# A change to a kernel

A Trainium2 kernel in Tile. Each change is traced through the code before it is run; then its result is given, and at the end why.

## The inputs

From the reference program:

~~~python
kernel_name = 'mk_pixart_resid_d2_seqx_r8_7837e1'
~~~

The reference program's inputs, by name, type and shape:

~~~text
x: float32 [16, 128, 128]
cond_1024: float32 [16, 128]
ctx_1024: float32 [16, 77, 128]
L0_xcond_attn1_wq: float32 [128, 1024]
L0_xcond_attn1_wk: float32 [128, 1024]
L0_xcond_attn1_wv: float32 [128, 1024]
L0_xcond_attn1_wo: float32 [1024, 128]
L0_xcond_attn1_bo: float32 [128]
L0_xcond_attn2_wq: float32 [128, 1024]
L0_xcond_attn2_wk: float32 [128, 1024]
L0_xcond_attn2_wv: float32 [128, 1024]
L0_xcond_attn2_wo: float32 [1024, 128]
L0_xcond_attn2_bo: float32 [128]
L0_xcond_ff_w1: float32 [128, 1024]
L0_xcond_ff_b1: float32 [1024]
L0_xcond_ff_w2: float32 [512, 128]
L0_xcond_ff_b2: float32 [128]
L0_xcond_norm1_w: float32 [128, 256]
L0_xcond_norm1_b: float32 [256]
L0_xcond_norm2_w: float32 [128, 256]
L0_xcond_norm2_b: float32 [256]
L0_xcond_norm3_w: float32 [128, 256]
L0_xcond_norm3_b: float32 [256]
L0_ffn_sg: float32 [352, 128]
L0_ffn_su: float32 [352, 128]
L0_ffn_sd: float32 [128, 352]
L0_ffn_rg: float32 [7, 352, 128]
L0_ffn_ru: float32 [7, 352, 128]
L0_ffn_rd: float32 [7, 128, 352]
L0_ffn_wr: float32 [7, 128]
L0_ffn_rb: float32 [7]
L1_xcond_q_mu: float32 [1, 1, 128]
L1_xcond_q_logsig: float32 [1, 1, 128]
L1_xcond_lnkv_g: float32 [128]
L1_xcond_lnkv_b: float32 [128]
L1_xcond_lnq_g: float32 [128]
L1_xcond_lnq_b: float32 [128]
L1_xcond_lnm_g: float32 [128]
L1_xcond_lnm_b: float32 [128]
L1_xcond_lnp_g: float32 [128]
L1_xcond_lnp_b: float32 [128]
L1_xcond_wk: float32 [128, 128]
L1_xcond_bk: float32 [128]
L1_xcond_wv: float32 [128, 128]
L1_xcond_bv: float32 [128]
L1_xcond_wq: float32 [128, 128]
L1_xcond_bq: float32 [128]
L1_xcond_wu: float32 [128, 128]
L1_xcond_bu: float32 [128]
L1_xcond_w1: float32 [128, 128]
L1_xcond_b1: float32 [128]
L1_xcond_w2: float32 [128, 128]
L1_xcond_b2: float32 [128]
L1_ffn_w_gate: float32 [128, 8]
L1_ffn_b_gate: float32 [8]
L1_ffn_W1: float32 [8, 128, 512]
L1_ffn_b1: float32 [8, 512]
L1_ffn_W2: float32 [8, 512, 128]
L1_ffn_b2: float32 [8, 128]
~~~

## The kernel

This version passes the check below.

~~~python
import math
from contextlib import ExitStack
import concourse.bass as bass
import concourse.tile as tile
from concourse import mybir
from concourse._compat import with_exitstack
from concourse.ap import dram_disjoint_views
from concourse.masks import make_identity
F32 = mybir.dt.float32
I32 = mybir.dt.int32
AF = mybir.ActivationFunctionType
ALU = mybir.AluOpType
AX = mybir.AxisListType
PSUM = bass.MemoryType.PSUM
P = 128
B = 16
D = 128
NC = 77
H = 16
DH = 64
EX0 = 8
I0 = 352
EX1 = 8
M1 = 512
T_SLOTS = 3
LN_EPS = 1e-5
HB = B // 2
WT = 1156
IP = 384
def n_tiles(pairs, ne):
    return (pairs + ne * (P - 1)) // P
C_NORM = 0
C_FFB1 = 6
C_LNKV, C_LNQ, C_LNM = 14, 16, 18
C_BK, C_BV, C_BQ, C_B1S = 20, 21, 22, 23
N_COLS = 24
(R_BO1, R_BO2, R_FFB2, R_QMU, R_QLS, R_LNPG, R_LNPB, R_BU, R_B2S) = range(9)
R_COND = 9
R_SMALL = 25
N_ROWS = 25 * 128 + 23
@with_exitstack
def pixart_kernel(
    ctx: ExitStack,
    tc: tile.TileContext,
    x: bass.AP,
    ctx_tok: bass.AP,
    ctx_feat: bass.AP,
    cond_t: bass.AP,
    cols: bass.AP,
    rows: bass.AP,
    norm_w: bass.AP,
    attn_w: bass.AP,
    glu_w: bass.AP,
    moe0_w: bass.AP,
    slot_w: bass.AP,
    moe1_w: bass.AP,
    gate_w: bass.AP,
    out: bass.AP,
):
    nc = tc.nc
    V, S, G, PE = nc.vector, nc.scalar, nc.gpsimd, nc.tensor
    const = ctx.enter_context(tc.tile_pool(name="const", bufs=1))
    sm = ctx.enter_context(tc.tile_pool(name="sm", bufs=6))
    zp = ctx.enter_context(tc.tile_pool(name="zp", bufs=2))
    att_ctx = ExitStack()
    psS = att_ctx.enter_context(tc.tile_pool(name="psS", bufs=2, space=PSUM))
    psT = att_ctx.enter_context(tc.tile_pool(name="psT", bufs=2, space=PSUM))
    psM = att_ctx.enter_context(tc.tile_pool(name="psM", bufs=2, space=PSUM))
    x0 = const.tile([P, B, D], F32, name="x0")
    r = const.tile([P, B, D], F32, name="r")
    cols_sb = const.tile([P, N_COLS], F32, name="cols_sb")
    condT = const.tile([P, B], F32, name="condT")
    normw = const.tile([P, 6, D], F32, name="normw")
    ctxT = const.tile([P, B * NC], F32, name="ctxT")
    brow = const.tile([P, 9, D], F32, name="brow")
    srow = const.tile([P, 23], F32, name="srow")
    gluw = const.tile([P, 12, D], F32, name="gluw")
    slotw = const.tile([P, 6, D], F32, name="slotw")
    gatew = const.tile([P, 15], F32, name="gatew")
    wsh = const.tile([P, 3 * IP], F32, name="wsh")
    xr = x.rearrange("b s d -> s b d")
    dma = nc.sync.dma_start
    wpool = att_ctx.enter_context(tc.tile_pool(name="w", bufs=4))
    def load_w(src, n, name):
        t = wpool.tile([P, n], F32, name=name, tag="w")
        dma(out=t, in_=src)
        return t
    dma(out=x0[:, 0:2, :], in_=xr[:, 0:2, :])
    dma(out=cols_sb, in_=cols)
    dma(out=condT, in_=cond_t)
    dma(out=normw, in_=norm_w.rearrange("p (k d) -> p k d", d=D))
    w_att = [load_w(attn_w[0], 2048, "wa0"), load_w(attn_w[1], 2048, "wa1")]
    dma(out=brow, in_=rows[0, 0 : 9 * D].partition_broadcast(P).rearrange("p (k d) -> p k d", d=D))
    dma(out=srow, in_=rows[0, R_SMALL * D : N_ROWS].partition_broadcast(P))
    for b in range(2, B, 2):
        dma(out=x0[:, b : b + 2, :], in_=xr[:, b : b + 2, :])
    dma(out=ctxT, in_=ctx_feat)
    w_att += [load_w(attn_w[2], 2048, "wa2"), load_w(attn_w[3], 2048, "wa3")]
    dma(out=gluw, in_=glu_w.rearrange("p (k d) -> p k d", d=D))
    dma(out=gatew, in_=gate_w)
    dma(out=wsh, in_=moe0_w[0:P, :])
    dma(out=slotw, in_=slot_w.rearrange("p (k d) -> p k d", d=D))
    dram = ctx.enter_context(tc.tile_pool(name="dram", bufs=1, space=bass.MemoryType.DRAM))
    zero_sb = zp.tile([P, 4, D], F32, name="zero_sb", tag="z")
    G.memset(zero_sb, 0.0)
    def scratch(nm, nt):
        z = dram.tile([nt * P, D], F32, name=f"sorted_z{nm}")
        y = dram.tile([nt * P, D], F32, name=f"sorted_y{nm}")
        for j in range(0, nt, 4):
            n = min(4, nt - j)
            dma(out=z[j * P : (j + n) * P, :].rearrange("(k p) d -> p k d", p=P), in_=zero_sb[:, :n, :])
        return z, y
    ident = const.tile([P, P], F32, name="ident")
    make_identity(nc, ident)
    def col(i, p=P):
        return cols_sb[:p, i : i + 1]
    ada_sc = const.tile([P, 3, B], F32, name="ada_sc")
    ada_sh = const.tile([P, 3, B], F32, name="ada_sh")
    for k in range(3):
        pe = psM.tile([P, 2, B], F32, name=f"ada{k}", tag="mm")
        for j in range(2):
            PE.matmul(pe[:, j, :], lhsT=normw[:, 2 * k + j, :], rhs=condT, start=True, stop=True)
        V.tensor_scalar(ada_sc[:, k, :], pe[:, 0, :], col(C_NORM + 2 * k), 1.0, ALU.add, ALU.add)
        V.tensor_scalar(ada_sh[:, k, :], pe[:, 1, :], col(C_NORM + 2 * k + 1), None, ALU.add)
    mhalf = const.tile([P, B], F32, name="mhalf")
    G.memset(mhalf, -0.5)
    def rsqrt(v, p, n, nm):
        y = sm.tile([P, B], F32, name=f"y{nm}", tag="y")[:p, :n]
        G.tensor_tensor(y, v, mhalf[:p, :n], ALU.pow)
        return y
    def ln_stats(src, p, n, nm):
        st = sm.tile([P, B, 6], F32, name=f"st{nm}", tag="st")[:p, :n, :]
        for i in range(n):
            V.bn_stats(st[:, i, :], src[:, i, :])
        me, qe, mo, qo = (st[:, :, k] for k in (1, 2, 4, 5))
        dm = sm.tile([P, B], F32, name=f"dm{nm}", tag="dm")[:p, :n]
        mean = sm.tile([P, B], F32, name=f"mv{nm}", tag="mv")[:p, :n]
        q = sm.tile([P, B], F32, name=f"qq{nm}", tag="qq")[:p, :n]
        V.tensor_tensor(dm, me, mo, ALU.subtract)
        V.scalar_tensor_tensor(q, qe, D * LN_EPS, qo, ALU.add, ALU.add)
        V.scalar_tensor_tensor(dm, dm, 0.25, dm, ALU.mult, ALU.mult)
        V.scalar_tensor_tensor(q, q, 1.0 / D, dm, ALU.mult, ALU.add)
        rs = rsqrt(q, p, n, nm)
        V.tensor_tensor(mean, me, mo, ALU.add)
        V.tensor_scalar(mean, mean, 0.5, None, ALU.mult)
        return rs, mean
    def normalize(dst, src, rs, mean, n):
        for i in range(n):
            V.tensor_scalar(
                dst[:, i, :], src[:, i, :], mean[:, i : i + 1], rs[:, i : i + 1], ALU.subtract, ALU.mult
            )
    t_tag = "t"
    def transpose_n(z, p, n, nm):
        t = psT.tile([P, 4, P], F32, name=f"t{nm}", tag=t_tag)
        for i in range(n):
            PE.transpose(t[:, i, :p], z[:, i, :], ident[:p, :p])
        return t
    def row_add(ap, k, n):
        G.tensor_tensor(ap, ap, brow[:, k, :].unsqueeze(1).to_broadcast([P, n, D]), ALU.add)
    GB = 2
    GT = GB * P
    def attn_prologue(g, ap_):
        ph, gi = divmod(g, B // GB)
        b0 = gi * GB
        rg = r[:, b0 : b0 + GB, :]
        z = zp.tile([P, 4, D], F32, name=f"za{g}", tag="z")
        if ph == 0:
            xg = x0[:, b0 : b0 + GB, :]
            rs, mean = ln_stats(xg, P, GB, f"i{g}")
            normalize(rg, xg, rs, mean, GB)
        rs, mean = ln_stats(rg, P, GB, f"j{g}")
        normalize(z, rg, rs, mean, GB)
        row_add(rg, R_BO1 if ph == 0 else R_BO2, GB)
        t = transpose_n(z, P, GB, f"a{g}")
        hT = zp.tile([P, 512], F32, name=f"ha{g}", tag="h")
        for i in range(GB):
            b = b0 + i
            S.activation(
                hT[:, i * P : (i + 1) * P], t[:, i, :], AF.Identity,
                bias=ada_sh[:, ph, b : b + 1], scale=ada_sc[:, ph, b : b + 1],
            )
        hT = hT[:, :GT]
        nk = P if ph == 0 else NC
        kvT = hT if ph == 0 else ctxT[:, b0 * NC : (b0 + GB) * NC]
        wqk, wvo = w_att[2 * ph], w_att[2 * ph + 1]
        qT = ap_.tile([P, 8, GT], F32, name=f"q{g}", tag="q")
        kT = ap_.tile([P, 8, GT], F32, name=f"k{g}", tag="k")
        v = ap_.tile([P, GB, H, DH], F32, name=f"v{g}", tag="v")
        for dst, src, w0, n in ((qT, hT, 0, GT), (kT, kvT, 1024, GB * nk)):
            for c in range(0, 8, 2):
                pq = psM.tile([P, 2, 256], F32, name=f"pq{g}_{w0}_{c}", tag="mm")
                for j in range(2):
                    w = w0 + (c + j) * P
                    PE.matmul(pq[:, j, :n], lhsT=wqk[:, w : w + P], rhs=src, start=True, stop=True)
                S.copy(dst[:, c : c + 2, :n], pq[:, :, :n])
        for i in range(GB):
            for hh in range(2):
                pv = psM.tile([P, 8, DH], F32, name=f"pv{g}_{i}_{hh}", tag="mm")
                PE.matmul(
                    pv[:nk].rearrange("p h d -> p (h d)"), lhsT=kvT[:, i * nk : (i + 1) * nk],
                    rhs=wvo[:, hh * 512 : (hh + 1) * 512], start=True, stop=True,
                )
                S.copy(v[:nk, i, hh * 8 : (hh + 1) * 8, :], pv[:nk])
        return dict(ph=ph, b0=b0, nk=nk, qT=qT, kT=kT, v=v, wo=wvo, g=g)
    def scores(st, i, hg, ap_):
        nk, nm = st["nk"], f"{st['g']}_{i}_{hg}"
        ps = psS.tile([P, 2, 512], F32, name=f"s{nm}", tag="s")
        for j in range(4):
            for par in range(2):
                h0, c = par * DH, 4 * hg + j
                PE.matmul(
                    ps[:, par, j * nk : (j + 1) * nk],
                    lhsT=st["qT"][h0 : h0 + DH, c, i * P : (i + 1) * P],
                    rhs=st["kT"][h0 : h0 + DH, c, i * nk : (i + 1) * nk],
                    start=True, stop=True,
                )
        pv = ps[:, :, : 4 * nk].rearrange("p a (j k) -> p a j k", k=nk)
        mx = sm.tile([P, 2, 4], F32, name=f"mx{nm}", tag="mx")
        V.tensor_reduce(mx, pv, AX.X, ALU.max)
        e = ap_.tile([P, 2, 4, P], F32, name=f"e{nm}", tag="e", bufs=4)[:, :, :, :nk]
        V.tensor_tensor(e, pv, mx.unsqueeze(3).to_broadcast([P, 2, 4, nk]), ALU.subtract)
        S.activation(e, e, AF.Exp, scale=1.0 / math.sqrt(DH))
        ri = sm.tile([P, 2, 4], F32, name=f"ri{nm}", tag="ri")
        V.tensor_reduce(ri, e, AX.X, ALU.add)
        V.reciprocal(ri, ri)
        G.tensor_tensor(e, e, ri.unsqueeze(3).to_broadcast([P, 2, 4, nk]), ALU.mult)
        return e
    def attend_t(st, i, hg, e, ap_):
        nk, nm = st["nk"], f"{st['g']}_{i}_{hg}"
        eT = ap_.tile([P, 2, 4, P], F32, name=f"eT{nm}", tag="eT", bufs=3)
        for par in range(2):
            t = psT.tile([P, 4, P], F32, name=f"te{nm}_{par}", tag="t")
            for j in range(4):
                PE.transpose(t[:nk, j, :], e[:, par, j, :], ident)
            (S.copy if par == 0 else V.tensor_copy)(eT[:nk, par], t[:nk])
        return eT
    def attend_v(st, i, hg, eT, oT):
        nk, nm = st["nk"], f"{st['g']}_{i}_{hg}"
        po = psM.tile([P, 4, P], F32, name=f"po{nm}", tag="mm")
        for j in range(4):
            for par in range(2):
                PE.matmul(
                    po[par * DH : (par + 1) * DH, j, :], lhsT=st["v"][:nk, i, 8 * hg + 2 * j + par, :],
                    rhs=eT[:nk, par, j, :], start=True, stop=True,
                )
        (S.copy if hg == 0 else V.tensor_copy)(oT[:, 4 * hg : 4 * hg + 4, :], po)
    def attn_project(st, i, oT):
        b = st["b0"] + i
        y = psM.tile([P, D], F32, name=f"ya{st['g']}_{i}", tag="mm")
        for c in range(8):
            PE.matmul(
                y, lhsT=oT[:, c, :], rhs=st["wo"][:, 1024 + c * D : 1024 + (c + 1) * D],
                start=(c == 0), stop=(c == 7),
            )
        V.tensor_tensor(r[:, b, :], y, r[:, b, :], ALU.add)
    def norm_t(g, nm):
        rg = r[:, 4 * g : 4 * g + 4, :]
        rs, mean = ln_stats(rg, P, 4, nm)
        z = zp.tile([P, 4, D], F32, name=f"z{nm}", tag="z")
        normalize(z, rg, rs, mean, 4)
        return transpose_n(z, P, 4, nm)
    def glu_prologue(g):
        t = norm_t(g, f"gl{g}")
        hT = zp.tile([P, 512], F32, name=f"hg{g}", tag="h")
        for i in range(4):
            b = 4 * g + i
            V.tensor_scalar(
                hT[:, i * P : (i + 1) * P], t[:, i, :], ada_sc[:, 2, b : b + 1], ada_sh[:, 2, b : b + 1],
                ALU.mult, ALU.add,
            )
        rg = r[:, 4 * g : 4 * g + 4, :]
        row_add(rg, R_FFB2, 4)
        G.tensor_tensor(rg, rg, x0[:, 4 * g : 4 * g + 4, :], ALU.add)
        return hT
    def token_major(y, lhs, rhs, n):
        for t in range(4):
            for c in range(n):
                PE.matmul(
                    y[:, t, :], lhsT=lhs(c)[:, t * P : (t + 1) * P], rhs=rhs(c),
                    start=(c == 0), stop=(c == n - 1),
                )
    NG = 2 * B // GB
    ap_ = att_ctx.enter_context(tc.tile_pool(name="att", bufs=2))
    if True:
        units = [(g, i) for g in range(NG) for i in range(GB)]
        states = {0: attn_prologue(0, ap_)}
        e_next = [scores(states[0], 0, hg, ap_) for hg in range(2)]
        late = None
        glu_h = {}
        for n, (g, i) in enumerate(units):
            if i == 0:
                if g + 1 < NG:
                    states[g + 1] = attn_prologue(g + 1, ap_)
                else:
                    glu_h[0] = glu_prologue(0)
            e = e_next
            if n + 1 < len(units):
                g1, i1 = units[n + 1]
                e_next = [scores(states[g1], i1, hg, ap_) for hg in range(2)]
            oT = ap_.tile([P, 8, P], F32, name=f"oT{g}_{i}", tag="oT")
            eT = [attend_t(states[g], i, hg, e[hg], ap_) for hg in range(2)]
            if late:
                attn_project(*late)
            for hg in range(2):
                attend_v(states[g], i, hg, eT[hg], oT)
            late = (states[g], i, oT)
        attn_project(*late)
    att_ctx.close()
    psS = ctx.enter_context(tc.tile_pool(name="psS2", bufs=2, space=PSUM))
    psX = ctx.enter_context(tc.tile_pool(name="psX", bufs=2, space=PSUM))
    psT = psM = ctx.enter_context(tc.tile_pool(name="psL", bufs=2, space=PSUM))
    t_tag = "mm"
    ph = ctx.enter_context(tc.tile_pool(name="ph", bufs=2))
    wt = ctx.enter_context(tc.tile_pool(name="wt", bufs=6))
    rt = ctx.enter_context(tc.tile_pool(name="rt", bufs=1))
    slp = ctx.enter_context(tc.tile_pool(name="slp", bufs=1))
    ctxn = slp.tile([NC, B, D], F32, name="ctxn")
    dma(out=ctxn, in_=ctx_tok.rearrange("b n d -> n b d"))
    cb = slp.tile([P, B, D], F32, name="cb")
    dma(
        out=cb,
        in_=rows[0, R_COND * D : (R_COND + B) * D].partition_broadcast(P).rearrange("p (b d) -> p b d", d=D),
    )
    def glu_body(g, hT):
        u = ph.tile([P, 4, 512], F32, name=f"u{g}", tag="act")
        for c in range(4):
            ps = psS.tile([P, 2, 512], F32, name=f"glu{g}_{c}", tag="s")
            for j in range(2):
                PE.matmul(ps[:, j, :], lhsT=gluw[:, 4 * j + c, :], rhs=hT, start=True, stop=True)
            ge = ph.tile([P, 512], F32, name=f"ge{g}_{c}", tag="gate")
            S.activation(ge, ps[:, 1, :], AF.Gelu, bias=col(C_FFB1 + 4 + c))
            V.scalar_tensor_tensor(u[:, c, :], ps[:, 0, :], col(C_FFB1 + c), ge, ALU.add, ALU.mult)
        y = psX.tile([P, 4, D], F32, name=f"yg{g}", tag="x")
        token_major(y, lambda c: u[:, c, :], lambda c: gluw[:, 8 + c, :], 4)
        rg = r[:, 4 * g : 4 * g + 4, :]
        V.tensor_tensor(rg, y, rg, ALU.add)
    def one_hot_max(lg, ne, nm, oh):
        m = sm.tile([P, 4], F32, name=f"m{nm}", tag="mmax")
        V.tensor_reduce(m, lg, AX.X, ALU.max)
        V.tensor_tensor(oh, lg, m.unsqueeze(2).to_broadcast([P, 4, ne]), ALU.is_equal)
        desc = srow[:, 23 - ne : 23].unsqueeze(1).to_broadcast([P, 4, ne])
        V.tensor_tensor(oh, oh, desc, ALU.mult)
        f = sm.tile([P, 4], F32, name=f"f{nm}", tag="fmax")
        V.tensor_reduce(f, oh, AX.X, ALU.max)
        V.tensor_tensor(oh, oh, f.unsqueeze(2).to_broadcast([P, 4, ne]), ALU.is_equal)
        return m
    def router(g, zT, w0, ne, bias0, nm):
        pl = psM.tile([P, 4, 8], F32, name=f"pl{nm}", tag="mm")
        for t in range(4):
            PE.matmul(pl[:, t, :ne], lhsT=zT[:, t * P : (t + 1) * P], rhs=gatew[:, w0 : w0 + ne], start=True, stop=True)
        lg = sm.tile([P, 4, 8], F32, name=f"lg{nm}", tag="lg")[:, :, :ne]
        V.tensor_tensor(lg, pl[:, :, :ne], srow[:, bias0 : bias0 + ne].unsqueeze(1).to_broadcast([P, 4, ne]), ALU.add)
        return lg
    before = rt.tile([P, P], F32, name="before")
    G.memset(before, 1.0)
    G.affine_select(
        out=before, in_=before, compare_op=ALU.is_gt, fill=0.0, base=0, pattern=[[1, P]], channel_multiplier=-1
    )
    ones = rt.tile([P, P], F32, name="ones")
    G.memset(ones, 1.0)
    NTM = n_tiles(2 * HB * P, EX0 - 1)
    tile0 = rt.tile([P, NTM], F32, name="tile0")
    G.iota(tile0, pattern=[[P, NTM]], base=0, channel_multiplier=0, allow_small_or_imprecise_dtypes=True)
    w_issue = []
    class Routed:
        def __init__(self, nm, half, ne, nk, w, w0):
            self.nm, self.b0, self.ne, self.nk, self.w, self.w0 = nm, half * HB, ne, nk, w, w0
            self.nt = n_tiles(nk * HB * P, ne)
            self.sz, self.sy = scratch(nm, self.nt)
            self.z = rt.tile([P, HB, D], F32, name=f"z{nm}", tag="z", bufs=2)
            self.oh = rt.tile([P, nk, HB, ne], F32, name=f"oh{nm}", tag="oh", bufs=2)
            self.any = rt.tile([P, HB + 1, ne], F32, name=f"any{nm}", tag="any", bufs=2)
            self.cum = rt.tile([P, HB + 1, ne], F32, name=f"cum{nm}", tag="cum", bufs=2)
            self.wk = rt.tile([P, nk, HB], F32, name=f"wk{nm}", tag="wk", bufs=2)
            V.memset(self.any[:, HB, :], 0.0)
            V.memset(self.cum[:, 0, :], 0.0)
        def group(self, i):
            return slice(4 * i, 4 * i + 4)
        def normed(self, i, nm):
            g = self.b0 // 4 + i
            rg = r[:, 4 * g : 4 * g + 4, :]
            rs, mean = ln_stats(rg, P, 4, nm)
            z = self.z[:, self.group(i), :]
            normalize(z, rg, rs, mean, 4)
            t = transpose_n(z, P, 4, nm)
            zT = rt.tile([P, 512], F32, name=f"zT{nm}", tag="zT", bufs=2)
            S.copy(zT, t.rearrange("p a b -> p (a b)"))
            return zT
        def count(self, i):
            for b in range(4 * i, 4 * i + 4):
                V.tensor_tensor(self.cum[:, b + 1, :], self.cum[:, b, :], self.any[:, b, :], ALU.add)
        def sort(self):
            nm, ne, nk, nt = self.nm, self.ne, self.nk, self.nt
            pr = psM.tile([P, HB + 1, ne], F32, name=f"rank{nm}", tag="mm")
            PE.matmul(pr, lhsT=before, rhs=self.any, start=True, stop=False)
            PE.matmul(pr, lhsT=ones, rhs=self.cum, start=False, stop=True)
            ci = rt.tile([P, ne], I32, name=f"ci{nm}", tag="ci")
            V.tensor_scalar(ci, pr[:, HB, :], float(P - 1), None, ALU.add)
            V.tensor_scalar(ci, ci, 7, 7, ALU.logical_shift_right, ALU.logical_shift_left)
            sc = [rt.tile([P, 16], F32, name=f"sc{nm}{k}", tag=f"sc{k}") for k in range(4)]
            for t in sc:
                V.memset(t[:, :8], 0.0)
            V.tensor_copy(sc[0][:, 8 : 8 + ne], ci)
            for k in range(3):
                V.tensor_tensor(
                    sc[k + 1][:, 8 : 8 + ne], sc[k][:, 8 : 8 + ne], sc[k][:, 8 - (1 << k) : 8 + ne - (1 << k)], ALU.add
                )
            ends, starts = sc[3][:, 8 : 8 + ne], sc[3][:, 7 : 7 + ne]
            past = rt.tile([P, NTM, 8], F32, name=f"past{nm}", tag="past")[:1, :nt, :ne]
            V.tensor_tensor(
                past, tile0[:1, :nt].unsqueeze(2).to_broadcast([1, nt, ne]),
                ends[:1].unsqueeze(1).to_broadcast([1, nt, ne]), ALU.is_ge,
            )
            te = rt.tile([1, NTM], F32, name=f"te{nm}", tag="te")[:, :nt]
            V.tensor_reduce(te, past, AX.X, ALU.add)
            self.row = rt.tile([1, NTM], I32, name=f"row{nm}", tag="row", bufs=2)[:, :nt]
            V.tensor_scalar(te, te, float(ne - 1), float(P), ALU.min, ALU.mult)
            V.tensor_scalar(self.row, te, float(self.w0), None, ALU.add)
            at = rt.tile([P, HB, ne], F32, name=f"at{nm}", tag="at")
            V.tensor_tensor(at, pr[:, :HB, :], starts.unsqueeze(1).to_broadcast([P, HB, ne]), ALU.add)
            V.tensor_tensor(self.oh, self.oh, at.unsqueeze(1).to_broadcast([P, nk, HB, ne]), ALU.mult)
            sl = rt.tile([P, nk, HB], F32, name=f"sl{nm}", tag="sl")
            V.tensor_reduce(sl, self.oh, AX.X, ALU.add)
            self.slot = rt.tile([P, nk * HB], I32, name=f"slot{nm}", tag="slot", bufs=2)
            V.tensor_copy(self.slot, sl.rearrange("p k b -> p (k b)"))
            self.ws = []
        def weights(self):
            j = len(self.ws)
            if j == self.nt:
                return
            w = wt.tile([P, WT], F32, name=f"w{self.nm}{j}", tag="w")
            with tc.issue_after(w_issue[-1]) if w_issue else ExitStack():
                row = nc.sync.value_load(
                    self.row[0:1, j : j + 1], min_val=self.w0, max_val=self.w0 + (self.ne - 1) * P
                )
                w_issue.append(dma(out=w[:, : self.w.shape[1]], in_=self.w[bass.ds(row, P), :]).ins)
            self.ws.append(w)
        def scatter(self):
            for _ in range(5):
                self.weights()
            views = dram_disjoint_views(self.sz, self.nk * HB)
            for n in range(self.nk * HB):
                G.indirect_dma_start(
                    out=views[n], out_offset=bass.IndirectOffsetOnAxis(ap=self.slot[:, n : n + 1], axis=0),
                    in_=self.z[:, n % HB, :], in_offset=None,
                )
        def tiles(self, up, down):
            zs = {}
            nxt = None
            for j in range(self.nt + 1):
                a = nxt
                if j < self.nt:
                    if j % 4 == 0:
                        n = min(4, self.nt - j)
                        zs = rt.tile([P, 4, D], F32, name=f"zs{self.nm}{j}", tag="zs", bufs=3)
                        dma(
                            out=zs[:, :n, :],
                            in_=self.sz[j * P : (j + n) * P, :].rearrange("(k p) d -> p k d", p=P),
                        )
                    t = psX.tile([P, P], F32, name=f"tn{self.nm}{j}", tag="x")
                    PE.transpose(t, zs[:, j % 4, :], ident)
                    zT = ph.tile([P, P], F32, name=f"zTn{self.nm}{j}", tag="zTn")
                    S.copy(zT, t)
                    nxt = up(self.ws[j], zT, f"{self.nm}{j}")
                if j > 0:
                    y = psX.tile([P, D], F32, name=f"yn{self.nm}{j}", tag="x")
                    ys = ph.tile([P, D], F32, name=f"ys{self.nm}{j}", tag="ysn", bufs=4)
                    down(self.ws[j - 1], a, y, ys)
                    self.weights()
                    nc.scalar.dma_start(out=self.sy[(j - 1) * P : j * P, :], in_=ys)
        def combine(self, i):
            for b in range(4 * i, 4 * i + 4):
                for k in range(self.nk):
                    yb = ph.tile([P, D], F32, name=f"yg{self.nm}{b}_{k}", tag="ygn", bufs=4)
                    n = k * HB + b
                    G.indirect_dma_start(
                        out=yb, out_offset=None, in_=self.sy,
                        in_offset=bass.IndirectOffsetOnAxis(ap=self.slot[:, n : n + 1], axis=0),
                    )
                    rb = r[:, self.b0 + b, :]
                    V.scalar_tensor_tensor(rb, yb, self.wk[:, k, b : b + 1], rb, ALU.mult, ALU.add)
    def moe0_route(R, i):
        nm, gs = f"{R.nm}{i}", R.group(i)
        zT = R.normed(i, nm)
        ne = EX0 - 1
        lg = router(nm, zT, 0, ne, 0, nm)
        m1 = one_hot_max(lg, ne, f"a{nm}", R.oh[:, 0, gs, :])
        oh1, oh2 = R.oh[:, 0, gs, :], R.oh[:, 1, gs, :]
        lg2 = sm.tile([P, 4, 8], F32, name=f"lg2{nm}", tag="lg2")[:, :, :ne]
        V.scalar_tensor_tensor(lg2, oh1, -3e38, lg, ALU.mult, ALU.add)
        m2 = one_hot_max(lg2, ne, f"b{nm}", oh2)
        V.tensor_tensor(R.any[:, gs, :], oh1, oh2, ALU.add)
        R.count(i)
        th = sm.tile([P, 4], F32, name=f"th{nm}", tag="th")
        V.tensor_tensor(th, m1, m2, ALU.subtract)
        S.activation(th, th, AF.Tanh, scale=0.5)
        V.tensor_scalar(R.wk[:, 0, gs], th, 0.5, 0.5, ALU.mult, ALU.add)
        V.tensor_scalar(R.wk[:, 1, gs], th, -0.5, 0.5, ALU.mult, ALU.add)
        return zT
    def silu_gate(a, gate, up, nm, n):
        th = ph.tile([P, 512], F32, name=f"th{nm}", tag="gate")[:, :n]
        S.activation(th, gate, AF.Tanh, scale=0.5)
        gs = ph.tile([P, 512], F32, name=f"gs{nm}", tag="gate2")[:, :n]
        V.scalar_tensor_tensor(gs, th, 1.0, gate, ALU.add, ALU.mult)
        V.scalar_tensor_tensor(a, gs, 0.5, up, ALU.mult, ALU.mult)
    def moe0_shared(R, i, zT):
        g = R.b0 // 4 + i
        a = ph.tile([P, 3, 512], F32, name=f"ma{g}", tag="act")
        for c in range(3):
            ps = psS.tile([P, 2, 512], F32, name=f"gu{g}_{c}", tag="s")
            for j in range(2):
                w = j * IP + c * P
                PE.matmul(ps[:, j, :], lhsT=wsh[:, w : w + P], rhs=zT, start=True, stop=True)
            silu_gate(a[:, c, :], ps[:, 0, :], ps[:, 1, :], f"s{g}_{c}", 512)
        y = psX.tile([P, 4, D], F32, name=f"ym{g}", tag="x")
        token_major(y, lambda c: a[:, c, :], lambda c: wsh[:, 2 * IP + c * D : 2 * IP + (c + 1) * D], 3)
        rg = r[:, 4 * g : 4 * g + 4, :]
        V.tensor_tensor(rg, y, rg, ALU.add)
    def moe0_up(w, zT, nm):
        hp = psS.tile([P, 2, 512], F32, name=f"gu{nm}", tag="s")
        for j in range(2):
            for c in range(3):
                k = j * IP + c * P
                PE.matmul(hp[:, j, c * P : (c + 1) * P], lhsT=w[:, k : k + P], rhs=zT, start=True, stop=True)
        a = ph.tile([P, IP], F32, name=f"a{nm}", tag="acts")
        silu_gate(a, hp[:, 0, :IP], hp[:, 1, :IP], nm, IP)
        return a
    def moe0_down(w, a, y, ys):
        for c in range(3):
            PE.matmul(
                y, lhsT=a[:, c * P : (c + 1) * P], rhs=w[:, 2 * IP + c * D : 2 * IP + (c + 1) * D],
                start=(c == 0), stop=(c == 2),
            )
        S.copy(ys, y)
    W_K, W_V, W_Q, W_U, W_1, W_2 = range(6)
    skT = slp.tile([P, B * NC], F32, name="skT")
    vu = slp.tile([NC, B, D + 1], F32, name="vu")
    slots = slp.tile([P, B, D], F32, name="slots")
    eqs = slp.tile([P, D], F32, name="eqs")
    def slot_context(g):
        b0, n = 4 * g, 4 * NC
        cg = ctxn[:, b0 : b0 + 4, :]
        rs, mean = ln_stats(cg, NC, 4, f"c{g}")
        z = zp.tile([P, 4, D], F32, name=f"zc{g}", tag="z")[:NC]
        normalize(z, cg, rs, mean, 4)
        t = transpose_n(z, NC, 4, f"c{g}")
        xT = zp.tile([P, 512], F32, name=f"hc{g}", tag="h")[:, :n]
        V.tensor_scalar(
            xT.rearrange("p (b n) -> p b n", n=NC), t[:, :, :NC], col(C_LNKV), col(C_LNKV + 1), ALU.mult, ALU.add
        )
        pk = psM.tile([P, 512], F32, name=f"pk{g}", tag="mm")
        PE.matmul(pk[:, :n], lhsT=slotw[:, W_K, :], rhs=xT, start=True, stop=True)
        V.tensor_scalar(skT[:, b0 * NC : b0 * NC + n], pk[:, :n], col(C_BK), None, ALU.add)
        pv = psM.tile([P, 512], F32, name=f"pvs{g}", tag="mm")
        PE.matmul(pv[:, :n], lhsT=slotw[:, W_V, :], rhs=xT, start=True, stop=True)
        vT = ph.tile([P, 512], F32, name=f"vT{g}", tag="gate")[:, :n]
        V.tensor_scalar(vT, pv[:, :n], col(C_BV), None, ALU.add)
        pu = psM.tile([P, 4, D], F32, name=f"pu{g}", tag="mm")
        for i in range(4):
            PE.matmul(pu[:NC, i, :], lhsT=vT[:, i * NC : (i + 1) * NC], rhs=slotw[:, W_U, :], start=True, stop=True)
        S.copy(vu[:, b0 : b0 + 4, 0:D], pu[:NC])
    def slot_prologue():
        G.memset(vu[:, :, D : D + 1], 1.0)
        row_add(cb, R_B2S, B)
        S.activation(eqs, brow[:, R_QLS, :], AF.Exp)
        for g in range(4):
            slot_context(g)
    def slot_init(g):
        sl, rg = slots[:, 4 * g : 4 * g + 4, :], r[:, 4 * g : 4 * g + 4, :]
        rs, mean = ln_stats(rg, P, 4, f"n{g}")
        normalize(sl, rg, rs, mean, 4)
        V.tensor_tensor(sl, sl, eqs.unsqueeze(1).to_broadcast([P, 4, D]), ALU.mult)
        row_add(sl, R_QMU, 4)
    SC = math.sqrt(D)
    def slot_norm_t(g, nm, c):
        sl = slots[:, 4 * g : 4 * g + 4, :]
        rs, mean = ln_stats(sl, P, 4, nm)
        z = zp.tile([P, 4, D], F32, name=f"z{nm}", tag="z")
        normalize(z, sl, rs, mean, 4)
        t = transpose_n(z, P, 4, nm)
        hT = zp.tile([P, 512], F32, name=f"h{nm}", tag="h")
        V.tensor_scalar(hT, t.rearrange("p a b -> p (a b)"), col(c), col(c + 1), ALU.mult, ALU.add)
        return hT
    def slot_query(it, g, spool):
        nm = f"q{it}_{g}"
        hT = slot_norm_t(g, nm, C_LNQ)
        row_add(slots[:, 4 * g : 4 * g + 4, :], R_BU, 4)
        pq = psM.tile([P, 512], F32, name=f"p{nm}", tag="mm")
        PE.matmul(pq, lhsT=slotw[:, W_Q, :], rhs=hT, start=True, stop=True)
        qT = spool.tile([P, 512], F32, name=f"qs{nm}", tag="qs")
        S.activation(qT, pq, AF.Identity, bias=col(C_BQ))
        return qT
    def slot_attend(it, g, qT, spool):
        nm, b0 = f"{it}_{g}", 4 * g
        pl = psM.tile([P, 4, P], F32, name=f"pls{nm}", tag="mm")[:NC]
        for i in range(4):
            b = b0 + i
            PE.matmul(
                pl[:, i, :], lhsT=skT[:, b * NC : (b + 1) * NC], rhs=qT[:, i * P : (i + 1) * P], start=True, stop=True
            )
        mx = sm.tile([P, 4], F32, name=f"smx{nm}", tag="smx")[:NC]
        V.tensor_reduce(mx, pl, AX.X, ALU.max)
        e = spool.tile([NC, 4, P], F32, name=f"se{nm}", tag="se")
        V.tensor_tensor(e, pl, mx.unsqueeze(2).to_broadcast([NC, 4, P]), ALU.subtract)
        S.activation(e, e, AF.Exp, scale=SC)
        ri = sm.tile([P, 4], F32, name=f"sri{nm}", tag="sri")[:NC]
        V.tensor_reduce(ri, e, AX.X, ALU.add)
        V.reciprocal(ri, ri)
        for i in range(4):
            G.tensor_scalar(e[:, i, :], e[:, i, :], ri[:, i : i + 1], 1e-8, ALU.mult, ALU.add)
        return e
    def slot_update(it, g, e):
        nm, b0 = f"{it}_{g}", 4 * g
        for h in range(2):
            pu = psM.tile([P, 2, D + 1], F32, name=f"su{nm}_{h}", tag="mm")
            for i in range(2):
                k = 2 * h + i
                PE.matmul(pu[:, i, :], lhsT=e[:, k, :], rhs=vu[:, b0 + k, :], start=True, stop=True)
            ri = sm.tile([P, 2], F32, name=f"sru{nm}_{h}", tag="sru")
            V.reciprocal(ri, pu[:, :, D])
            for i in range(2):
                sl = slots[:, b0 + 2 * h + i, :]
                V.scalar_tensor_tensor(sl, pu[:, i, 0:D], ri[:, i : i + 1], sl, ALU.mult, ALU.add)
    def slot_mlp_in(it, g):
        return slot_norm_t(g, f"m{it}_{g}", C_LNM)
    def slot_mlp(it, g, hT, spool):
        nm = f"{it}_{g}"
        sl = slots[:, 4 * g : 4 * g + 4, :]
        G.tensor_tensor(sl, sl, cb[:, 4 * g : 4 * g + 4, :], ALU.add)
        p1 = psM.tile([P, 512], F32, name=f"p1{nm}", tag="mm")
        PE.matmul(p1, lhsT=slotw[:, W_1, :], rhs=hT, start=True, stop=True)
        ge = spool.tile([P, 512], F32, name=f"sge{nm}", tag="qs")
        S.activation(ge, p1, AF.Gelu, bias=col(C_B1S))
        y = psM.tile([P, 4, D], F32, name=f"ys{nm}", tag="mm")
        token_major(y, lambda c: ge, lambda c: slotw[:, W_2, :], 1)
        V.tensor_tensor(sl, y, sl, ALU.add)
    def slot_close(it, g):
        sl = slots[:, 4 * g : 4 * g + 4, :]
        rs, mean = ln_stats(sl, P, 4, f"p{it}_{g}")
        normalize(sl, sl, rs, mean, 4)
        V.tensor_tensor(sl, sl, brow[:, R_LNPG, :].unsqueeze(1).to_broadcast([P, 4, D]), ALU.mult)
        row_add(sl, R_LNPB, 4)
    def moe1_route(R, i):
        nm, gs = f"{R.nm}{i}", R.group(i)
        zT = R.normed(i, nm)
        lg = router(nm, zT, 7, EX1, 7, nm)
        m = one_hot_max(lg, EX1, nm, R.oh[:, 0, gs, :])
        V.tensor_copy(R.any[:, gs, :], R.oh[:, 0, gs, :])
        R.count(i)
        ex = sm.tile([P, 4, 8], F32, name=f"ex{nm}", tag="lg2")
        V.tensor_tensor(ex, lg, m.unsqueeze(2).to_broadcast([P, 4, EX1]), ALU.subtract)
        S.activation(ex, ex, AF.Exp)
        pm = R.wk[:, 0, gs]
        V.tensor_reduce(pm, ex, AX.X, ALU.add)
        V.reciprocal(pm, pm)
    def moe1_up(w, zT, nm):
        hp = psS.tile([P, 2, 512], F32, name=f"h1{nm}", tag="s")
        for c in range(4):
            PE.matmul(
                hp[:, c // 2, (c % 2) * P : (c % 2 + 1) * P], lhsT=w[:, c * P : (c + 1) * P], rhs=zT,
                start=True, stop=True,
            )
        b1 = 2 * M1
        a0 = ph.tile([P, 2, P], F32, name=f"a{nm}", tag="acts")
        a1 = ph.tile([P, 2, P], F32, name=f"c{nm}", tag="acts2")
        for c in range(2):
            S.activation(a0[:, c, :], hp[:, 0, c * P : (c + 1) * P], AF.Relu, bias=w[:, b1 + c : b1 + c + 1])
            V.tensor_scalar(
                a1[:, c, :], hp[:, 1, c * P : (c + 1) * P], w[:, b1 + 2 + c : b1 + 3 + c], 0.0, ALU.add, ALU.max
            )
        return a0[:, 0, :], a0[:, 1, :], a1[:, 0, :], a1[:, 1, :]
    def moe1_down(w, a, y, ys):
        for c in range(4):
            PE.matmul(y, lhsT=a[c], rhs=w[:, M1 + c * D : M1 + (c + 1) * D], start=(c == 0), stop=(c == 3))
        V.tensor_tensor(ys, y, w[:, 2 * M1 + 4 : 2 * M1 + 4 + D], ALU.add)
    spool = ctx.enter_context(tc.tile_pool(name="sp", bufs=4))
    outr = out.rearrange("b s d -> s b d")
    def slot_turns(half):
        gs = (2 * half, 2 * half + 1)
        for g in gs:
            slot_init(g)
        for it in range(T_SLOTS):
            qs = [slot_query(it, g, spool) for g in gs]
            es = [slot_attend(it, g, q, spool) for g, q in zip(gs, qs)]
            for g, e in zip(gs, es):
                slot_update(it, g, e)
            hs = [slot_mlp_in(it, g) for g in gs]
            for g, h in zip(gs, hs):
                slot_mlp(it, g, h, spool)
            for g in gs:
                slot_close(it, g)
        for g in gs:
            rg = r[:, 4 * g : 4 * g + 4, :]
            V.tensor_tensor(rg, rg, slots[:, 4 * g : 4 * g + 4, :], ALU.add)
    m0 = [Routed(f"m0{h}", h, EX0 - 1, 2, moe0_w, P) for h in range(2)]
    zT0 = {}
    def glu_route(g):
        if g < 3:
            glu_h[g + 1] = glu_prologue(g + 1)
        glu_body(g, glu_h[g])
    glu_route(0)
    glu_route(1)
    for i in range(2):
        zT0[i] = moe0_route(m0[0], i)
    m0[0].sort()
    m0[0].scatter()
    glu_route(2)
    glu_route(3)
    for i in range(2):
        moe0_shared(m0[0], i, zT0[i])
    for i in range(2):
        zT0[i] = moe0_route(m0[1], i)
    m0[1].sort()
    slot_prologue()
    m0[0].tiles(moe0_up, moe0_down)
    m0[1].scatter()
    for i in range(2):
        moe0_shared(m0[1], i, zT0[i])
        m0[0].combine(i)
    slot_turns(0)
    m0[1].tiles(moe0_up, moe0_down)
    for i in range(2):
        m0[1].combine(i)
    m1 = [Routed(f"m1{h}", h, EX1, 1, moe1_w, 0) for h in range(2)]
    for i in range(2):
        moe1_route(m1[0], i)
    m1[0].sort()
    m1[0].scatter()
    slot_turns(1)
    m1[0].tiles(moe1_up, moe1_down)
    for i in range(2):
        moe1_route(m1[1], i)
    m1[1].sort()
    m1[1].scatter()
    for h in range(2):
        if h:
            m1[1].tiles(moe1_up, moe1_down)
        for i in range(2):
            m1[h].combine(i)
            b0 = h * HB + 4 * i
            dma(out=outr[:, b0 : b0 + 4, :], in_=r[:, b0 : b0 + 4, :])
def _layout(a):
    import numpy as np
    cat = np.concatenate
    def chunks(w):
        return cat(np.split(w, w.shape[0] // P, axis=0), axis=1)
    def column(*vs):
        return cat([v.reshape(-1, P).T for v in vs], axis=1)
    l0, l1 = "L0_xcond_", "L1_xcond_"
    cols = column(
        *[a[f"{l0}norm{k}_b"] for k in (1, 2, 3)], a[l0 + "ff_b1"],
        *[a[l1 + n] for n in ("lnkv_g", "lnkv_b", "lnq_g", "lnq_b", "lnm_g", "lnm_b", "bk", "bv", "bq", "b1")],
    )
    rows = cat(
        [a[l0 + n].ravel() for n in ("attn1_bo", "attn2_bo", "ff_b2")]
        + [a[l1 + n].ravel() for n in ("q_mu", "q_logsig", "lnp_g", "lnp_b", "bu", "b2")]
        + [a["cond_1024"].ravel(), a["L0_ffn_rb"], a["L1_ffn_b_gate"], np.arange(8, 0, -1, dtype=np.float32)]
    )[None]
    attn = []
    for k in ("attn1_", "attn2_"):
        attn.append(cat([a[l0 + k + "wq"], a[l0 + k + "wk"]], axis=1))
        attn.append(cat([a[l0 + k + "wv"], chunks(a[l0 + k + "wo"])], axis=1))
    f = "L0_ffn_"
    gs = [a[f + "sg"], *a[f + "rg"]]
    us = [a[f + "su"], *a[f + "ru"]]
    ds = [a[f + "sd"], *a[f + "rd"]]
    def wide(w):
        return cat([w, np.zeros((w.shape[0], IP - I0), np.float32)], axis=1)
    moe0 = [cat([wide(g.T), wide(u.T), chunks(wide(d).T)], axis=1) for g, u, d in zip(gs, us, ds)]
    moe1 = [
        cat([w1, chunks(w2), b1.reshape(-1, P).T, np.broadcast_to(b2, (P, D))], axis=1)
        for w1, w2, b1, b2 in zip(*[a["L1_ffn_" + n] for n in ("W1", "W2", "b1", "b2")])
    ]
    return {
        "x": a["x"],
        "ctx_tok": a["ctx_1024"],
        "ctx_feat": a["ctx_1024"].reshape(B * NC, D).T,
        "cond_t": a["cond_1024"].T,
        "cols": cols,
        "rows": rows,
        "norm_w": cat([a[f"{l0}norm{k}_w"] for k in (1, 2, 3)], axis=1),
        "attn_w": np.stack(attn),
        "glu_w": cat([a[l0 + "ff_w1"], chunks(a[l0 + "ff_w2"])], axis=1),
        "moe0_w": cat(moe0, axis=0),
        "slot_w": cat([a[l1 + n] for n in ("wk", "wv", "wq", "wu", "w1", "w2")], axis=1),
        "moe1_w": cat(moe1, axis=0),
        "gate_w": cat([a[f + "wr"].T, a["L1_ffn_w_gate"]], axis=1),
    }
def kernel(**inputs):
    import numpy as _np
    import concourse.bacc as _bacc
    import concourse.tile as _tile
    from concourse import mybir as _mybir
    from concourse.bass_utils import run_bass_kernel_spmd as _run
    nc = _bacc.Bacc("TRN2", target_bir_lowering=False, num_devices=1)
    arrays, args = {}, []
    for name, v in _layout({k: _np.asarray(v) for k, v in inputs.items()}).items():
        v = _np.ascontiguousarray(v)
        arrays[f"in_{name}_dram"] = v
        args.append(nc.dram_tensor(f"in_{name}_dram", v.shape, _mybir.dt.from_np(v.dtype), kind="ExternalInput").ap())
    args.append(nc.dram_tensor("out_0_dram", (B, P, D), _mybir.dt.float32, kind="ExternalOutput").ap())
    with _tile.TileContext(nc) as tc:
        pixart_kernel(tc, *args)
    r = _run(nc, [arrays], core_ids=[0])
    return r.results[0]["out_0_dram"]
~~~

## The check

Each version is built for the chip and then run in the instruction-level simulator with its race detector on. The run must end, and the outputs must be finite and agree with the reference within bounds. A version can fail by a data race, a semaphore race, a deadlock, NaN or inf, wrong values, a read of memory that it has not written, or a refusal by the build. The simulator fills memory that was never written with NaN and refuses most reads of bytes that still belong to an earlier tile. Tile gives a tile its slot at its first write; tiles of one tag take their slots in the order in which the code first writes them, while other ready work may be reordered; a deadlock over slots is found when the kernel is built.

## Change 1, to the kernel above

~~~diff
--- before.py
+++ after.py
@@ -675,58 +675,80 @@
         V.tensor_tensor(ys, y, w[:, 2 * M1 + 4 : 2 * M1 + 4 + D], ALU.add)
     spool = ctx.enter_context(tc.tile_pool(name="sp", bufs=4))
     outr = out.rearrange("b s d -> s b d")
-    def slot_turns(half):
+    def slot_steps(half):
         gs = (2 * half, 2 * half + 1)
         for g in gs:
             slot_init(g)
+        yield
         for it in range(T_SLOTS):
-            qs = [slot_query(it, g, spool) for g in gs]
-            es = [slot_attend(it, g, q, spool) for g, q in zip(gs, qs)]
+            qs = []
+            for g in gs:
+                qs.append(slot_query(it, g, spool))
+                yield
+            es = []
+            for g, q in zip(gs, qs):
+                es.append(slot_attend(it, g, q, spool))
+                yield
+            hs = []
             for g, e in zip(gs, es):
                 slot_update(it, g, e)
-            hs = [slot_mlp_in(it, g) for g in gs]
+                hs.append(slot_mlp_in(it, g))
+                yield
             for g, h in zip(gs, hs):
                 slot_mlp(it, g, h, spool)
+                yield
             for g in gs:
                 slot_close(it, g)
+            yield
         for g in gs:
             rg = r[:, 4 * g : 4 * g + 4, :]
             V.tensor_tensor(rg, rg, slots[:, 4 * g : 4 * g + 4, :], ALU.add)
+    TURN = 9
+    def advance(steps, n):
+        for _ in range(n):
+            next(steps, None)
     m0 = [Routed(f"m0{h}", h, EX0 - 1, 2, moe0_w, P) for h in range(2)]
     zT0 = {}
-    def glu_route(g):
+    def glu(g):
         if g < 3:
             glu_h[g + 1] = glu_prologue(g + 1)
         glu_body(g, glu_h[g])
-    glu_route(0)
-    glu_route(1)
+    glu(0)
+    glu(1)
     for i in range(2):
         zT0[i] = moe0_route(m0[0], i)
     m0[0].sort()
     m0[0].scatter()
-    glu_route(2)
-    glu_route(3)
+    glu(2)
+    glu(3)
     for i in range(2):
         moe0_shared(m0[0], i, zT0[i])
+    m0[0].tiles(moe0_up, moe0_down)
     for i in range(2):
         zT0[i] = moe0_route(m0[1], i)
     m0[1].sort()
+    m0[1].scatter()
     slot_prologue()
-    m0[0].tiles(moe0_up, moe0_down)
-    m0[1].scatter()
     for i in range(2):
+        m0[0].combine(i)
         moe0_shared(m0[1], i, zT0[i])
-        m0[0].combine(i)
-    slot_turns(0)
+    sl = [slot_steps(h) for h in range(2)]
+    advance(sl[0], 1 + 2 * TURN)
     m0[1].tiles(moe0_up, moe0_down)
     for i in range(2):
         m0[1].combine(i)
+    advance(sl[1], 1)
+    for _ in range(TURN):
+        advance(sl[0], 1)
+        advance(sl[1], 1)
+    advance(sl[0], 1)
     m1 = [Routed(f"m1{h}", h, EX1, 1, moe1_w, 0) for h in range(2)]
+    advance(sl[1], TURN // 2)
     for i in range(2):
         moe1_route(m1[0], i)
     m1[0].sort()
     m1[0].scatter()
-    slot_turns(1)
+    advance(sl[1], 99)
     m1[0].tiles(moe1_up, moe1_down)
     for i in range(2):
         moe1_route(m1[1], i)
~~~

### Trace

1. The diff, hunk by hunk.
 - `slot_turns` becomes the generator `slot_steps`, with a `yield` after each piece. `slot_mlp_in` moves into the `slot_update` loop. Touches zp tags "z" and "h", psL tag "mm", and sp tags "qs" and "se".
 - `TURN = 9` and `advance` are new. `glu_route` is renamed `glu`.
 - `m0[0].tiles` moves ahead of `moe0_route(m0[1], i)`. `m0[1].scatter()` moves ahead of `slot_prologue()`. `m0[0].combine(i)` now precedes `moe0_shared(m0[1], i, ...)`. Touches wt "w", rt tags and r.
 - `slot_turns(0)` becomes 19 steps, then nine alternating pairs with half 1, then the tail. `slot_turns(1)` is spread over one step, nine steps, four steps and 99 steps.

2. Step counting. `slot_steps` yields once after `slot_init`. Each trip then yields 2 (query), 2 (attend), 2 (update with mlp_in), 2 (mlp) and 1 (close), which is 9 and matches TURN. `advance(sl[0], 1 + 2 * TURN)` makes 19 calls: init, it=0 and it=1. The nine alternations run it=2 of half 0 beside it=0 of half 1. The next `advance(sl[0], 1)` resumes after yield 28, runs the residual add and exhausts the generator; `next(steps, None)` absorbs the stop. Half 1 has then made 10 calls. `TURN // 2` = 4 runs both queries and both attends of it=1, and 99 finishes it. No step is lost.

3. Are the values of r still ordered? Half 0's `slot_init` reads groups 0 and 1 after `moe0_shared(m0[0])` and both `m0[0].combine(i)`. Half 1's init reads groups 2 and 3 after `moe0_shared(m0[1])` and both `m0[1].combine(i)`. `moe1_route(m1[0])` follows half 0's residual add, and `moe1_route(m1[1])` follows `advance(sl[1], 99)`. The swap of combine and shared touches disjoint groups: 0 and 1 against 2 and 3. The dataflow is unchanged.

4. Can the moved `tiles` starve the weights? Tag "w" has `bufs=6`. `scatter` loads ws[0..4]. At j=1 `down(self.ws[0], ...)` precedes `self.weights()`, which loads ws[5]; at trip j it loads ws[4+j], which needs ws[j-2] released. `m0[0].tiles` loads its whole set before `m0[1].scatter()` begins, the same tag order as before. The rt tag "zT" has `bufs=2`: m0[0]'s two are read by `moe0_shared(m0[0])` before `moe0_route(m0[1])` writes the next two, and m0[1]'s two are read by its `moe0_shared` before m1 writes. Closed by those call positions.

5. The rt tags "z", "oh", "any", "cum" and "wk" have two slots. m1's constructor memsets `any` and `cum`, whose earlier holders end in `m0[h].sort()`. The `wk` and `slot` holders end in `combine`. All of these precede the new writers in the code.

6. Are the sp tags deep enough for two halves at once? `bufs=4`. In the alternation the queries write qs for groups 0, 2, 1 and 3: four slots. The four attends read them and write four "se" tiles. The updates read those. The "sge" tiles of `slot_mlp` reuse "qs" after all four attends. Four suffice.

7. Is zp tag "h" deep enough? `zp` has `bufs=2`, and `slot_norm_t` ends in `hT = zp.tile([P, 512], F32, name=f"h{nm}", tag="h")`. In a query the following `PE.matmul(pq, ..., rhs=hT)` uses it at once, so only one is outstanding per query. For `slot_mlp_in` the tile is kept in `hs` until `slot_mlp`. In the first 19 steps a single half runs: h for groups 0 and 1, then two `slot_mlp` calls. Two slots fit there.

8. The alternating pass, pairs 5 to 8. Code order is:
 - half 0: update g0, mlp_in g0, writing h(a);
 - half 1: update g2, mlp_in g2, writing h(b);
 - half 0: update g1, mlp_in g1, writing h(c);
 - half 1: update g3, mlp_in g3, writing h(d);
 - half 0: `slot_mlp` g0, the first reader of h(a); then g2, g1, g3.
 h(c) needs h(a)'s slot, and h(a) is released only after the matmul `PE.matmul(p1, lhsT=slotw[:, W_1, :], rhs=hT, ...)` of g0, which is written later in the code.

9. Could the scheduler simply run g0's p1 matmul early? Other ready work may move, so the late position alone does not prove a block. p1 is `psM.tile([P, 512], F32, ..., tag="mm")`. By then `psT = psM` is the pool psL with `bufs=2` and `t_tag = "mm"`, so `transpose_n` takes its tile from the same pool and tag. The closures read these names at call time, so the second binding holds.

10. Tag "mm" in code order after h(b): su(g1) twice, t(g1), su(g3) twice, t(g3), p1(g0). The su tiles drain into `slots` through V operations that need no "h". t(g1) is written by the transposes; its reader is `V.tensor_scalar(hT, t..., col(c), col(c + 1), ...)`, which is h(c)'s first write and has no slot. t(g1) therefore keeps one "mm" slot. The su(g3) tiles pass through the other slot. t(g3) then takes it, and its reader is h(d)'s first write, which stands behind h(c). Both "mm" slots are held.

11. p1(g0) must be first written after t(g1) and t(g3) in that tag, and finds no slot. The ring is: h(c) waits for h(a)'s release, that waits for p1(g0), p1(g0) waits for a release of t(g1) or t(g3), and t(g1) waits for h(c). No reordering breaks it, because first writes within a tag keep code order. Could PSUM offer a third slot? The pool states `bufs=2`, and psS2 (2 × 4 KiB, four banks), psX (two banks) and psL (two banks) fill the 8 banks of 2 KiB that the Trainium skill gives on its PSUM page.

12. Remaining places. Tag "z" tiles are read by transposes, which do get "mm" slots up to t(g3), so no extra edge arises. The four-step advance of half 1 ends after its attends with only "se" tiles outstanding, which `moe1_route` does not use. `TURN`, `advance` and `sl` are bound before use; the inner `sl` names of other functions are local. New operands and shapes: none.

13. Weighing. Dataflow, counts, weights and rt tags hold. The one fault is the slot cycle between zp "h" (two slots, four tiles outstanding) and psL "mm" in the interleaved update/mlp_in steps. It does not depend on timing and would be met while the build allocates slots, ahead of any simulated value. The forecast is a deadlock.

Verdict before the run: it deadlocks (chance of passing: 4 in 100).

### Result

The version deadlocked.

~~~text
DeadlockException: Deadlock detected!
Tile scm110_9612 (needed by I-9616, InstMemset from kernel.py::402) is waiting for a slot of tag 'sc0' of pool 'rt' (bufs=1); all of that tag's slots are held by scm100_8534.
Tile scm111_9613 (needed by I-9617, InstMemset from kernel.py::402) is waiting for a slot of tag 'sc1' of pool 'rt' (bufs=1); all of that tag's slots are held by scm101_8535.
Tile scm112_9614 (needed by I-9618, InstMemset from kernel.py::402) is waiting for a slot of tag 'sc2' of pool 'rt' (bufs=1); all of that tag's slots are held by scm102_8536.
Tile scm113_9615 (needed by I-9619, InstMemset from kernel.py::402) is waiting for a slot of tag 'sc3' of pool 'rt' (bufs=1); all of that tag's slots are held by scm103_8537.
Tile hm2_1_8122 (needed by I-8123, InstTensorScalarPtr from kernel.py::582) is waiting for a slot of tag 'h' of pool 'zp' (bufs=2); all of that tag's slots are held by hm0_2_8080, hm2_0_8038.
Tile p12_0_8167 (needed by I-8168, InstMatmult from kernel.py::631) is waiting for a slot of tag 'mm' of pool 'psL' (bufs=2); all of that tag's slots are held by tm0_3_8159, tm2_1_8117.
If the tiles on a line above must be live at the same time, raise bufs= for their tag or give some of them another tag.
  line 824, in kernel: with _tile.TileContext(nc) as tc:
~~~

## Trying a fix

Steps 8 to 11 found it: `hm2_1_8122` waits behind `hm0_2_8080` and `hm2_0_8038` (bufs=2), while `p12_0_8167` waits behind `tm0_3_8159` and `tm2_1_8117`. Running `slot_mlp_in` within the `slot_mlp` step leaves no "h" tile outstanding across a `yield`; the `scm11` waits follow downstream.

~~~diff
--- before.py
+++ after.py
@@ -690,11 +690,9 @@
                 es.append(slot_attend(it, g, q, spool))
                 yield
-            hs = []
             for g, e in zip(gs, es):
                 slot_update(it, g, e)
-                hs.append(slot_mlp_in(it, g))
                 yield
-            for g, h in zip(gs, hs):
-                slot_mlp(it, g, h, spool)
+            for g in gs:
+                slot_mlp(it, g, slot_mlp_in(it, g), spool)
                 yield
             for g in gs:
~~~

Each `slot_mlp_in` tile is now consumed by the next p1 matmul before another "h" tile is written, so two slots suffice for both halves. The step count stays 9 and no space is added. The normalisation still precedes the addition of `cb`, so values should hold. Tags "qs" and "se" still peak at four of four slots. The remaining risk is a second fault in the moved `tiles` or `scatter` calls, though their live ranges close in code order. Chance of passing: 91 in 100.

The patched version passed the check.

The pass confirms that the slot ring is gone and that no other fault hid behind it in the check; the patched version was not run on a chip. The patch cures the fault: no `h` tile stays live over a `yield`, and the nine steps per trip remain. It gives up the change's joining of `slot_mlp_in` to `slot_update`, and the code order that put both groups' `slot_mlp_in` before the first `slot_mlp`. More `bufs` for tag `h` is another place to mend; its space is untested.

## Why change 1 failed

The deciding rules are in the check: a tile gets its slot at its first write, and tiles of one tag are first written in code order.

What protected these lines in the kernel above was that `slot_turns` ran one half at a time. `hs = [slot_mlp_in(it, g) for g in gs]` then left two `h` tiles outstanding for the two slots of `zp`.

On a chip. The build stops while the instructions are being ordered, so no program exists and nothing reaches a chip.

The trace in hindsight. Steps 8 to 11 decided it, and they hold. The step counts recheck: 1 + 2 × 9 = 19 calls, 1 + 3 × 9 = 28 yields for the init and three trips. The result settles step 9's doubt whether p1 could be moved early: it could not. Step 5 did not list the `sc` tags, which the message also names; the patched version passed with them untouched, so they were a consequence.

To carry over. When two generators are interleaved, count for each tag the tiles written before the first is released, across both. Where that exceeds `bufs`, check whether the releasing instruction waits, through data or through a slot of the same or another tag, on the tile that has no slot.
